# A change to a kernel

A Trainium2 kernel in raw Bass for eight cores. Each change is traced through the code before it is run; then its result is given, and at the end why.

## The inputs

From the reference program:

~~~python
kernel_name = 'mk_xattn_ffn_d1_seqx_r4_6da7fd'
~~~

The reference program's inputs, by name, type and shape, before any split over the cores:

~~~text
x: float32 [16, 256, 512]
ctx_2048: float32 [16, 256, 512]
mask_Bx1x2048_fk1: float32 [16, 1, 512]
L0_xattn_Wq: float32 [256, 256]
L0_xattn_bq: float32 [256]
L0_xattn_Wk: float32 [256, 256]
L0_xattn_bk: float32 [256]
L0_xattn_Wv: float32 [256, 256]
L0_xattn_bv: float32 [256]
L0_ffn_lut: float32 [16]
L0_ffn_gate_idx: int32 [1376, 512]
L0_ffn_up_idx: int32 [1376, 512]
L0_ffn_down_idx: int32 [512, 1376]
~~~

## The kernel

This version passes the check below. Parts that the changes do not touch are left out, as marked.

~~~python
import math
from contextlib import ExitStack
import concourse.bass as bass
from concourse import mybir
ALU = mybir.AluOpType
ACT = mybir.ActivationFunctionType
X = mybir.AxisListType.X
F32 = mybir.dt.float32
F16 = mybir.dt.float16
BF16 = mybir.dt.bfloat16
F32R = mybir.dt.float32r
I32 = mybir.dt.int32
U32 = mybir.dt.uint32
U16 = mybir.dt.uint16
F8 = mybir.dt.float8e4
P = 128
CORES = 8
BATCHES, C, T = 16, 256, 512
B = BATCHES // CORES
H, D = 16, 16
INTER, LUT = 1376, 16
# ... lines 22 to 25 left out
WCOLS = DOWN0 + IT * T
Q = 32
LQ = LUT // 4
GROUP = 512
GROUPS = -(-WCOLS // GROUP)
LOOKS = 2 * GROUPS
# ... lines 32 to 38 stand in the diff
SLOTS = 3
QPART = (0, 0, 1)
# ... lines 41 to 47 stand in the diff
KMASK = (0, 1, 0, 1)
MAXROW = 4 * 14 + EXTRA
HIGH = 0xFFFFF000
# ... lines 51 to 56 left out
STEPS = 16
PAIRS = 2
TURNS = PAIRS * STEPS
# ... lines 60 to 73 stand in the diff
    if b == 0 and m < len(FIRST_STEPS):
        made += [("step", b, n) for n in FIRST_STEPS[m]]
    elif m + LEAD < TURNS:
# ... lines 77 to 90 stand in the diff
BY_DVE = [e for e in RING if e[0] not in ("ks", "qs")]
def looks_at(b, m):
    return [n for n in range(LOOKS) if LOOK_TURN[n] == b * TURNS + m]
# ... lines 94 to 100 stand in the diff
    return spread_turn(k // 2) - 2 + k % 2
def wait(eng, sem, value):
    if value > 0:
        eng.wait_ge(sem, value)
def settle(eng, sem):
    eng.sem_inc(sem, 1)
# ... lines 107 to 113 stand in the diff
    with ExitStack() as keep:
        w = keep.enter_context(nc.sbuf_tensor("w", [P, 2, WCOLS], F16))
# ... lines 116 to 124 stand in the diff
    def sb_in(some, name, shape, dt=F32):
        return some.enter_context(nc.sbuf_tensor(name, shape, dt))
    def sem(name):
        return st.enter_context(nc.semaphore(name))
    qs = sb("qs", [P, 2, 4, T])
    ks = sb("ks", [P, 2, 4, T])
    vt = sb("vt", [P, 2, 2, 4, 8, DW])
    with ExitStack() as early:
        zero = sb_in(early, "zero", [P, 4, T])
# ... lines 134 to 148 stand in the diff
    diag = sb("diag", [P, 2, LQ, Q], F16)
    eye = sb("eye", [P, Q])
    weight = sb("weight", [P, 2])
    bits16 = sb("bits16", [P, 2], U16)
    lut_q = sb("lut_q", [P, 3, LQ])
    pick = sb("pick", [P, 4])
    picked = sb("picked", [P, LQ, 4])
# ... lines 156 to 161 stand in the diff
    mv = sb("mv", [P, 2, 2])
# ... lines 163 to 166 left out
    mt = sb("mt", [16, 2, 2, P])
# ... lines 168 to 177 left out
        qp = sb_in(some, "qp", [P, 2, T])
        kp = sb_in(some, "kp", [P, 2, T])
# ... lines 180 to 197 left out
        ps_j = some.enter_context(nc.psum_tensor("ps_j", [P, 512], F32))
        ps_t = some.enter_context(nc.psum_tensor("ps_t", [P, 2, 512], F32))
        ps_o = some.enter_context(nc.psum_tensor("ps_o", [P, 512], F32))
# ... lines 201 to 207 left out
    bias_in = sem("bias_in")
# ... lines 209 to 211 left out
    ring_out = sem("ring_out")
    ring_act = sem("ring_act")
    hold_done = sem("hold_done")
# ... lines 215 to 219 left out
    mask_in = sem("mask_in")
    mrow_out = sem("mrow_out")
    blank_out = sem("blank_out")
# ... lines 223 to 233 stand in the diff
    mb_in = sem("mb_in")
    idx_in = [sem("idx_in%d" % r) for r in range(IDXS)]
# ... lines 236 to 238 left out
    rstd_rdy = sem("rstd_rdy")
# ... lines 240 to 246 stand in the diff
    mask_set = [sem("mask_set%d" % s) for s in range(4)]
    t_done = sem("t_done")
# ... lines 249 to 254 stand in the diff
    tm_in = sem("tm_in")
# ... lines 256 to 287 left out
    def by_dma(b, s):
# ... lines 289 to 295 stand in the diff
        if e in HELD:
            eng.wait_ge(hold_done, HELD.index(e) + 1)
        else:
            eng.wait_ge(ring_done, PLACE[e] + 1)
    def drained(eng, e):
        if e in HELD:
            eng.wait_ge(hold_out, HELD.index(e) + 1)
        elif e in BY_ACT:
            eng.wait_ge(ring_act, BY_ACT.index(e) + 1)
        else:
            eng.wait_ge(ring_out, BY_DVE.index(e) + 1)
# ... lines 307 to 315 stand in the diff
        wait(eng, hot_rdy, 2 * (j - 1))
        settle(eng, settled)
# ... lines 318 to 320 left out
    def spread_mask(eng, b, s):
        for side, dst in ((0, qs), (1, ks)):
            rows = mask_rows[bass.ds(b, 1), side, :, :].rearrange("o s t -> (o s) t")
            eng.dma_start(dst[EXTRA:P:4, s // 2, 2 * (s % 2):2 * (s % 2) + 2, :],
                          rows.unsqueeze(1).to_broadcast([2 * D, 2, T])).then_inc(mask_set[s], 16)
    def make_words(eng, k):
        j, at = k // 2, k % 2 * GROUP
        n = group_width(k)
        eng.wait_ge(idx_in[k % IDXS], 16 * (k // IDXS + 1))
        if j >= 2 and k % 2 == 0:
            eng.wait_ge(spread_in[j % REPS], 64 * (j // REPS))
        eng.activation(words[:, j % 2, at:at + n], idx_sb[:, k % IDXS, 0:n], ACT.Exp, scale=LN2).then_inc(words_rdy, 1)
# ... lines 333 to 340 stand in the diff
            def load_rows(b):
                sp.dma_start(xn[:], x[bass.ds(b, 1), :, :].rearrange("o (p t) f -> p (o t) f", p=P)
                             ).then_inc(rows_in, 16)
            def load_context(b, par):
                sp.dma_start(cm[:], ctx[bass.ds(b, 1), :, :].rearrange("o (p t) f -> p (o t) f", p=P)
                             ).then_inc(ctx_in, 16)
                sp.dma_start(mb[:, par, :], mask[bass.ds(b, 1), 0, :].to_broadcast([P, T])).then_inc(mb_in, 16)
            def stack(b, s, readers):
                half, g2 = s // 2, s % 2
                for which, name in enumerate("kq" if b == 0 else "qk"):
                    dst, parts = {"q": (qs, QPART), "k": (ks, KPART)}[name]
# ... lines 352 to 355 left out
                    for slot in range(SLOTS):
                        sp.dma_start(dst[slot:P:4, half, 2 * g2:2 * g2 + 2, :],
                                     src[64 * g2:64 * g2 + 64, parts[slot], :]).then_inc(stack_in[s], 16)
            def gather(b, s):
# ... lines 360 to 365 stand in the diff
                for i in range(4):
# ... lines 367 to 411 stand in the diff
                    if turn == 18 and last:
# ... lines 413 to 420 stand in the diff
            batches(body)
            gather(B, 0)
            for n in range(NG):
                if n + 1 < NG:
                    load_group(n + 1)
                for t in range(GTT):
                    for c, cols in enumerate(down_columns(n, t)):
                        sp.wait_ge(f_res_rdy, n * GTT + (t + 1) + c)
                        settle(sp, settled)
                        sp.dma_start(out[n, t * P:(t + 1) * P, cols], res[:, t, cols]).then_inc(f_stored[t], 16)
            sp.wait_ge(f_stored[0], 16 * NG)
            sp.wait_ge(f_stored[1], 16 * (NG + 1))
# ... lines 433 to 441 stand in the diff
                               pattern=[[-1, P]], channel_multiplier=1).then_inc(ident_rdy, 1)
            pool.dma_start(mask_sq[:], mask.rearrange("b o (j p) -> (b o j) p", p=P)).then_inc(mask_sq_in, 16)
# ... lines 444 to 446 left out
            for base, slot in ((SEL2, 0), (SEL2, 1), (SEL1, 0)):
# ... lines 448 to 454 stand in the diff
            pool.memset(vt[:, :, :, :, :, D:DW], 1.0).then_inc(ones_rdy, 1)
# ... lines 456 to 458 left out
            def load_indices(k):
                wait(pool, words_rdy, k - IDXS + 1)
                pool.dma_start(idx_sb[:, k % IDXS, 0:group_width(k)], idx[:, k * GROUP:k * GROUP + group_width(k)]
                               ).then_inc(idx_in[k % IDXS], 16)
# ... lines 463 to 466 left out
            def mask_values(b, par, half):
                drained(pool, ("v", b, half))
                drained(pool, ("mask", 0, 0))
                pool.tensor_tensor(vt[:, par, half, :, :, 0:D], vt[:, par, half, :, :, 0:D],
                                   mcol[:, b, :].unsqueeze(2).unsqueeze(3).to_broadcast([P, 4, 8, D]), ALU.mult
                                   ).then_inc(v_rdy, 1)
            pool.wait_ge(half_rdy, 1)
# ... lines 474 to 488 stand in the diff
                settle(pool, settled)
                pool.dma_start(den_rows[half, :, :].rearrange("h (c t) -> (h c) t", t=64),
# ... lines 491 to 518 left out
            def load_tm(b, par):
                m8 = mask[bass.ds(b, 1), 0, :].rearrange("o (c t) -> o c t", t=64)
                pool.dma_start(tm[:, par, :], m8.to_broadcast([8, 8, 64])).then_inc(tm_in, 16)
            def body(b, par, last=False):
# ... lines 523 to 530 stand in the diff
                        settle(pool, settled)
                        spread_mask(pool, b + 1 if turn > 0 else b, s % 4)
# ... lines 533 to 548 left out
            pool.wait_ge(stored, 16 * 2 * B)
            for n in range(1, NG):
                f_inv_std(n)
# ... lines 552 to 558 stand in the diff
                act.wait_ge(pv_done, n * 4 + 4)
# ... lines 560 to 563 left out
                act.activation(o_sb[:, p2, :], ps_o[:], ACT.Copy).then_inc(o_rdy, 1)
            def load_weight(name, half):
                w_sb, of = {"q": (wq_sb, wq), "k": (wk_sb, wk)}[name]
# ... lines 567 to 585 stand in the diff
            load_weight("k", 1)
            load_weight("q", 1)
            act.dma_start(wv_sb[:], wv.rearrange("(p k) o -> p k o", p=P)).then_inc(wv_in, 16)
            act.dma_start(bv_b[:], bv.to_broadcast([P, C])).then_inc(bv_in, 16)
            def body(b, par, last=False):
                for m in range(TURNS):
# ... lines 592 to 595 left out
                    act.wait_ge(t_done, b * TURNS + (m + 1))
                    if pp == 0:
# ... lines 598 to 603 stand in the diff
                        act.activation(w[:, part, k * GROUP:k * GROUP + group_width(k)], ps_j[:, 0:group_width(k)],
                                       ACT.Copy).then_inc(look_out, 1)
                    if not last and m - 1 in NEXT_JOBS and NEXT_JOBS[m - 1] in "qk":
                        which = "qk".index(NEXT_JOBS[m - 1])
                        raise_part(("qk"[which], b + 1, m // (TURNS // 2)))
# ... lines 609 to 633 stand in the diff
                    act.wait_ge(turned, n * GTT + (t + 1))
# ... lines 635 to 638 left out
            def group(n, par, last=False):
                for i in range(IT):
# ... lines 641 to 643 left out
                    act.activation(sil[0:w, i % 2, :], ps_g[0:w, i % 2, 0:GT], ACT.Silu,
                                   scale=scales[0:w, 0:1]).then_inc(sil_rdy, 1)
# ... lines 646 to 650 left out
        def _(dve):
            links = [0]
            def link(ins):
                links[0] += 1
                ins.then_inc(dv, 1)
# ... lines 656 to 661 stand in the diff
                    ins = dve.bn_stats(stats[:, t, :], xn[:, t, :])
                link(ins)
                settle(dve, settled)
                for t in range(2):
                    ins = dve.bn_aggr(mv[:, t, :], stats[:, t, :])
                link(ins)
                dve.tensor_scalar(ve[:], mv[:, :, 1], EPS, None, ALU.add).then_inc(var_rdy, 1)
            def normalise(b):
                dve.wait_ge(rstd_rdy, b + 1)
                for t in range(2):
                    ins = dve.tensor_scalar(xn[:, t, :], xn[:, t, :], mv[:, t, 0:1], rstd[:, t:t + 1],
                                            ALU.subtract, ALU.mult)
                ins.then_inc(xn_rdy, 1)
            def full(e):
# ... lines 676 to 682 stand in the diff
                bias = b_sb[:, half:half + 1] if name == "q" else b_sb[:, 2 + half:3 + half]
                if (b, half) == (1, 0):
                    drained(dve, (name + "s", 0, 1))
                if (b, half) == (1, 1):
                    for s in range(2):
# ... lines 688 to 694 stand in the diff
                full(e)
                wait(dve, pv_done, (b - 1) * 16)
                dve.wait_ge(bv_in, 16)
                dve.tensor_tensor(vt[:, par, half, :, :, 0:D],
                                  place_of(e).rearrange("p (j h d) -> p j h d", j=4, d=D),
                                  bv_b[:, half * P:(half + 1) * P].rearrange("p (h d) -> p h d", d=D)
                                  .unsqueeze(1).to_broadcast([P, 4, 8, D]), ALU.add
                                  ).then_inc(hold_out if e in HELD else ring_out, 1)
# ... lines 703 to 709 stand in the diff
                                         op0=ALU.mult, op1=ALU.subtract).then_inc(ring_out, 1)
            def maxima(b, n):
                s, col = n // QTURNS, n % QTURNS
                full(("step", b, n))
                dve.tensor_reduce(mx[:, s % 2, col:16:8], place_of(("step", b, n)), X, ALU.max).then_inc(ring_out, 1)
            def hot(k, t):
# ... lines 716 to 744 left out
            def table_pick():
                dve.wait_ge(ident_rdy, 2)
# ... lines 747 to 752 stand in the diff
            def table_parts():
                link(dve.reciprocal(lt[:, 3:4], lt[:, 2:3]))
                link(dve.tensor_scalar(lt[:, 4:5], lt[:, 3:4], 2.0 ** 8, None, ALU.mult))
                link(dve.tensor_scalar(lut_q[:, 0, :], lut_q[:, 0, :], lt[:, 4:5], None, ALU.mult))
                link(dve.tensor_copy(lut16[:], lut_q[:, 0, :]))
                link(dve.tensor_copy(lut_q[:, 1, :], lut16[:]))
                link(dve.tensor_tensor(lut_q[:, 2, :], lut_q[:, 0, :], lut16[:], ALU.subtract))
            def table_unscale():
                link(dve.tensor_scalar(scales[:, 0:1], lt[:, 2:3], 2.0 ** -19, None, ALU.mult))
                link(dve.tensor_scalar(scales[:, 1:2], lt[:, 3:4], 2.0 ** -24, None, ALU.mult))
                link(dve.tensor_scalar(lt[:, 5:6], lt[:, 2:3], lt[:, 2:3], None, ALU.mult))
                link(dve.tensor_scalar(lt[:, 6:7], lt[:, 5:6], lt[:, 2:3], None, ALU.mult))
                link(dve.tensor_scalar(scales[:, 2:3], lt[:, 6:7], 2.0 ** -3, None, ALU.mult))
            def table_weights():
                for col, of in ((0, (64.0, 32.0, 8.0, 0.5)), (1, (2056.0, 4112.0, 8224.0, 16448.0))):
                    link(dve.tensor_scalar(weight[:, col:col + 1], pick[:, 0:1], of[0], None, ALU.mult))
                    for a in range(1, 4):
                        link(dve.scalar_tensor_tensor(out=weight[:, col:col + 1], in0=pick[:, a:a + 1], scalar=of[a],
                                                      in1=weight[:, col:col + 1], op0=ALU.mult, op1=ALU.add))
                for k in range(2):
# ... lines 773 to 824 stand in the diff
# ... lines 825 to 833 left out
            def parts(n, par):
# ... lines 835 to 849 left out
            def body(b, par, last=False):
                for m in range(TURNS):
                    for name, of, n in entries_of(b, m):
                        if name == "step":
                            maxima(of, n)
# ... lines 855 to 861 stand in the diff
                        which = "qk".index(NEXT_JOBS[m - 2])
                        cut_high(("qk"[which], b + 1, m // (TURNS // 2)), 4 * b + 4 + 2 * (m // (TURNS // 2)) + which)
                    for k in range(1, GROUPS):
# ... lines 865 to 873 stand in the diff
# ... lines 874 to 883 left out
            def group(n, par, last=False):
# ... lines 885 to 901 left out
                for t in range(GTT):
                    wait(dve, f_stored[t % 2], n * 16)
                    for c, cols in enumerate(down_columns(n, t)):
                        dve.wait_ge(down_done, n * GTT + (t + 1) + c)
                        dve.scalar_tensor_tensor(out=res[:, t % 2, cols], in0=down_place(t, cols),
                                                 scalar=scales[:, 2:3], in1=xg[:, par, t, cols],
                                                 op0=ALU.mult, op1=ALU.add).then_inc(f_res_rdy, 1)
            for n in range(NG):
# ... lines 910 to 916 stand in the diff
                if name == "q":
                    pe.wait_ge(xn_rdy, b + 1)
# ... lines 919 to 931 stand in the diff
                k, part = n // 2, n % 2
                wide = group_width(k)
# ... lines 934 to 939 stand in the diff
# ... lines 940 to 943 left out
            def pair_scores(ps, left, right, half, pair, at):
                for hp in range(2):
                    rows = slice(64 * hp, 64 * hp + 64)
                    ins = pe.matmul(ps[:, hp, :], left[rows, half, pair, at:at + P].bitcast(F32R),
# ... lines 948 to 958 stand in the diff
                        pe.matmul(ps[:, pair, :], sel[:, at:at + 2 * P:2].bitcast(F32R),
# ... lines 960 to 988 left out
            def values(b, par, g):
# ... lines 990 to 992 left out
                if j == 0:
                    wait(pe, o_rdy, b * 4 + s)
# ... lines 995 to 1001 stand in the diff
                                    probs[:, g % 2, i, :], start=(j == 0), stop=(j == 3))
# ... lines 1003 to 1018 stand in the diff
                    wait(pe, xt_rdy, n * GTT + (t - 1))
# ... lines 1020 to 1025 left out
            def body(b, par, last=False):
                for m in range(TURNS):
                    g, pp = m // PAIRS, m % PAIRS
# ... lines 1029 to 1035 stand in the diff
                                fill(e)
                        if g > 0:
# ... lines 1038 to 1044 stand in the diff
                    wait(pe, exp_done, b * TURNS + m)
                    pair_scores(ps_t, ks, qs, half, 2 * g2 + pp, j * P).then_inc(t_done, 1)
# ... lines 1047 to 1093 left out
def kernel(x, ctx_2048, mask_Bx1x2048_fk1, L0_xattn_Wq, L0_xattn_bq, L0_xattn_Wk, L0_xattn_bk, L0_xattn_Wv,
# ... lines 1095 to 1105 left out
    def by_row(v):
        v = a(v)
# ... lines 1108 to 1115 stand in the diff
    split = {"x": a(x), "ctx": a(ctx_2048), "mask": a(mask_Bx1x2048_fk1)}
# ... lines 1117 to 1124 left out
~~~

## The check

Each version is built for the chip and then run in the instruction-level simulator with its race detector on. The run must end, and the outputs must be finite and agree with the reference within bounds. A version can fail by a data race, a semaphore race, a deadlock, NaN or inf, wrong values, a read of memory that it has not written, or a refusal by the build. The simulator fills memory that was never written with NaN and refuses most reads of bytes that still belong to an earlier tile. The race detector takes semaphore waits and drains, with what follows from them, as order. Queue order serves between TensorE's matmuls and transposes, except in the row-tile case below; on another engine it does not order a compute instruction's write after an earlier compute instruction's read, whatever the distance. It also counts as data races, when nothing orders them, two engines on one PSUM bank and 32-partition quadrant, reads included; two matmuls from different row tiles of one tiling mode into one bank and quadrant; and two Pool instructions in which different Q7 cores both read or both write the same 16 partitions, the cores being counted from each operand's start partition. A wait on an engine's compute instruction covers its earlier compute instructions. Most reads of SBUF or PSUM bytes last written under another tensor's name are refused, padding included.

## Change 1, to the kernel above

~~~diff
--- before.py
+++ after.py
@@ -32,7 +32,7 @@
 REPS = 2
 WIDE = 2 * GROUP
 IDXS = 3
-FIRST_GROUPS = 6
+FIRST_GROUPS = 4
 NEG = 1.0e6
 LN2 = math.log(2.0)
 EPS = 1e-5
@@ -41,7 +41,7 @@
 KPART = (1, 0, 0)
 SEL2, SEL1, MSEL = 8, 528, 1056
 SEL_AT = {"q": (SEL2, SEL1 - 4), "k": (SEL2 - 2, SEL1)}
-WARM = 32
+WARM, KEEP = 28, (0, 3, 5)
 EXTRA = 3
 MASKS = 4
 QMASK = (0, 0, 1, 1)
@@ -60,14 +60,17 @@
 QTURNS = TURNS // 4
 LEAD = 11
 RINGS = 2
-FIRST_STEPS = ((8,), (9,), (10, 11), (12, 13), (14, 15))
-NEXT_JOBS = {4: "v", 7: "q", 9: "k", 19: "v", 23: "q", 25: "k"}
-MAX_TURNS = (5, 13, 21, 29)
-LOOK_TURN = [1 + n * (B * TURNS - 3) // (LOOKS - 1) for n in range(LOOKS)]
+FIRST_STEPS = ((8,), (9,), (10,), (11, 12), (13, 14), (15,), (16,), (17,), (18, 19))
+EARLY = 6
+V_LATE = 4
+NEXT_JOBS = {9: "q", 11: "k", 13: "v", 19: "v", 23: "q", 25: "k"}
+MAX_TURNS = ((6, 13, 21, 29), (5, 13, 21))
+FIRST_LOOKS = (2, 4, 6, 7)
+LOOK_TURN = list(FIRST_LOOKS) + [8 + n * (B * TURNS - 10) // (LOOKS - len(FIRST_LOOKS) - 1) for n in range(LOOKS - len(FIRST_LOOKS))]
 def first_entries():
     steps = [("step", 0, n) for n in range(QTURNS)]
     stacks = [(name, 0, s) for s in range(2) for name in ("ks", "qs")]
-    return [("mask", 0, 0), ("k", 0, 0), ("q", 0, 0)] + stacks[0:2] + steps + [("max", 0, 0)] + stacks[2:4]
+    return [("k", 0, 0), ("q", 0, 0)] + stacks[0:2] + steps + [("max", 0, 0), ("mask", 0, 0)] + stacks[2:4]
 def entries_of(b, m):
     last = b == B - 1
     made = []
@@ -77,14 +80,16 @@
         made.append(("step", b, m + LEAD))
     elif not last:
         made.append(("step", b + 1, m + LEAD - TURNS))
-    if m in MAX_TURNS and not (last and m == MAX_TURNS[-1]):
-        s = MAX_TURNS.index(m) + 1
+    if m in MAX_TURNS[b]:
+        s = MAX_TURNS[b].index(m) + 1
         made.append(("max", b + s // 4, s % 4))
+    if b == 0 and m == V_LATE:
+        made.append(("v", 0, 1))
     if m in NEXT_JOBS and not last:
         made.append((NEXT_JOBS[m], b + 1, m // (TURNS // 2)))
     return made
 FIRST = first_entries()
-HELD = [("k", 0, 1), ("q", 0, 1), ("v", 0, 0), ("v", 0, 1)]
+HELD = [("k", 0, 1), ("q", 0, 1), ("v", 0, 0)]
 RING = FIRST + [e for b in range(B) for m in range(TURNS) for e in entries_of(b, m)]
 PLACE = {e: i for i, e in enumerate(RING)}
 BY_ACT = [e for e in RING if e[0] in ("ks", "qs")]
@@ -94,7 +99,7 @@
 def group_width(k):
     return min(GROUP, WCOLS - k * GROUP)
 def hot_turn(k, t):
-    return LOOK_TURN[2 * k - 3] + 1 + t if k > 1 else t
+    return (LOOK_TURN[2 * k - 3] + 1 + t) if k > 1 else 1 + 2 * k + k * t
 def spread_turn(j):
     return hot_turn(2 * j - 3, 1) + 1
 def words_turn(k):
@@ -107,7 +112,7 @@
 def batches(body):
     for b in range(B):
         body(b, b % 2, last=b == B - 1)
-def build(nc, x, ctx, mask, wq, bq, wk, bk, wv, bv, lut, idx, out):
+def build(nc, x, ctx, mask, wq, bqk, wk, wv, bv, lut, idx, out):
     xmid = nc.dram_tensor("xmid", [B, C, T], F32, kind="Internal").ap()
     mask_rows = nc.dram_tensor("mask_rows", [B, 2, 2 * D, T], F32, kind="Internal").ap()
     den_rows = nc.dram_tensor("den_rows", [2, H // 2, T], F32, kind="Internal").ap()
@@ -116,9 +121,9 @@
         scales = keep.enter_context(nc.sbuf_tensor("scales", [P, 4], F32))
         ident16 = keep.enter_context(nc.sbuf_tensor("ident16", [P, P], F16))
         with ExitStack() as st:
-            layer(nc, st, x, ctx, mask, wq, bq, wk, bk, wv, bv, lut, idx, xmid, mask_rows, den_rows,
+            layer(nc, st, x, ctx, mask, wq, bqk, wk, wv, bv, lut, idx, xmid, mask_rows, den_rows,
                   w, scales, ident16, out)
-def layer(nc, st, x, ctx, mask, wq, bq, wk, bk, wv, bv, lut, idx, xmid, mask_rows, den_rows,
+def layer(nc, st, x, ctx, mask, wq, bqk, wk, wv, bv, lut, idx, xmid, mask_rows, den_rows,
           w, scales, ident16, out):
     def sb(name, shape, dt=F32):
         return st.enter_context(nc.sbuf_tensor(name, shape, dt))
@@ -134,15 +139,18 @@
         picks = sb_in(early, "picks", [P, 4, T])
     probs = sb("probs", [P, 2, 4, T])
     mb = sb("mb", [P, 2, T])
+    mshift = sb("mshift", [P, 2])
     mcol = sb("mcol", [P, 2, 4])
     mask_sq = sb("mask_sq", [B * 4, P])
     o_sb = sb("o_sb", [P, 2, T])
+    with ExitStack() as early:
+        nz = sb_in(early, "nz", [P, 2, T])
     num = sb("num", [P, 2, T])
+    mz = nz[:, 1, :]
     rows2 = sb("rows2", [P, 2, T])
     rb, xr = rows2[:, 0, :], rows2[:, 1, :]
     sel = picks[:, 0:3, :].rearrange("p a t -> p (a t)")
     msel = sel[:, MSEL:MSEL + 2 * P].rearrange("p (o r) -> p o r", o=2)
-    mz = picks[:, 3, :]
     den = sb("den", [64, 2, 64])
     rden = sb("rden", [64, 2, 64])
     tm = sb("tm", [64, 2, 64])
@@ -156,6 +164,7 @@
     ident = sb("ident", [P, P])
     b_sb = sb("b_sb", [P, 4])
     lut_b = sb("lut_b", [P, 3, LUT])
+    lutw = sb("lutw", [P, 2, LQ])
     lut16 = sb("lut16", [P, LQ], F16)
     lt = sb("lt", [P, 8])
     stats = sb("stats", [P, 2, 6])
@@ -223,11 +232,11 @@
     blank_rdy = sem("blank_rdy")
     ones_set = sem("ones_set")
     sel_rdy = sem("sel_rdy")
-    mparts_rdy = sem("mparts_rdy")
     ident_rdy = sem("ident_rdy")
     half_rdy = sem("half_rdy")
     ones_rdy = sem("ones_rdy")
     diag_rdy = sem("diag_rdy")
+    diag_set = sem("diag_set")
     dv = sem("dv")
     rows_in = sem("rows_in")
     ctx_in = sem("ctx_in")
@@ -240,7 +249,6 @@
     xn_rdy = sem("xn_rdy")
     raised = sem("raised")
     hi_rdy = sem("hi_rdy")
-    hi_out = sem("hi_out")
     mlow_rdy = sem("mlow_rdy")
     parts_rdy = sem("parts_rdy")
     stack_in = [sem("stack_in%d" % s) for s in range(4)]
@@ -249,6 +257,7 @@
     exp_done = sem("exp_done")
     pv_done = sem("pv_done")
     max_in = sem("max_in")
+    max0_in = sem("max0_in")
     hot_rdy = sem("hot_rdy")
     o_rdy = sem("o_rdy")
     gathered = [sem("gathered0"), sem("gathered1")]
@@ -289,7 +298,7 @@
         return b + 1 if s >= 2 else b
     def place_of(e):
         if e in HELD:
-            return (ps_t[:, 0, :], ps_t[:, 1, :], ps_j[:], ps_o[:])[HELD.index(e)]
+            return (ps_t[:, 0, :], ps_t[:, 1, :], ps_j[:])[HELD.index(e)]
         at = 2 * (PLACE[e] % RINGS)
         return ps_s[:, at:at + 2, :] if e[0] in ("step", "ks", "qs") else ps_s[:, at, :]
     def filled(eng, e):
@@ -307,9 +316,7 @@
     def parts_of(name, b, half):
         if (name, b, half) in HELD:
             return {"k": o_sb, "q": rows2}[name]
-        return {"k": (k0, kp)[b], "q": (q0, qp)[b]}[name]
-    def rows_of(name, b, half):
-        return {"k": o_sb, "q": rows2}[name] if (name, b, half) in FIRST else parts_of(name, b, half)
+        return {"k": kp, "q": qp}[name]
     def spread_words(eng, j):
         n = min(WIDE, WCOLS - j * WIDE)
         eng.wait_ge(words_rdy, min(2 * j + 2, GROUPS))
@@ -333,8 +340,13 @@
     def cut_low(eng, e, cuts):
         low = parts_of(*e)[:, 1, :]
         eng.wait_ge(hi_rdy, cuts + 1)
-        eng.tensor_tensor(low.bitcast(F32R) if e in FIRST else low, rows_of(*e)[:, 1, :], rows_of(*e)[:, 0, :],
-                          ALU.subtract).then_inc(parts_rdy, 1)
+        eng.tensor_tensor(low, low, parts_of(*e)[:, 0, :], ALU.subtract).then_inc(parts_rdy, 1)
+    def max_rows(eng, n):
+        half, g2 = n % 4 // 2, n % 2
+        drained(eng, ("max", n // 4, n % 4))
+        for part in range(2):
+            eng.dma_start(qs[MAXROW + 4 * part:P:64, half, 2 * g2:2 * g2 + 2, :],
+                          mt[:, g2, part, :]).then_inc(max_in if n else max0_in, 16)
     with nc.Block() as block:
         @block.sync
         def _(sp):
@@ -360,6 +372,8 @@
                 if 4 * b + s == 0:
                     return
                 half, g2 = ((s - 1) % 4) // 2, (s - 1) % 2
+                if 4 * b + s == 1:
+                    sp.wait_ge(mrow_out, 16 * (2 * MASKS + B))
                 sp.wait_ge(o_rdy, b * 4 + s)
                 settle(sp, settled)
                 wait(sp, res_rdy, b * 2 + (-2, -1, -1, 0)[s])
@@ -367,45 +381,28 @@
                     sp.dma_start(num[64 * g2 + 16 * i:64 * g2 + 16 * i + 16, half, :],
                                  o_sb[32 * i:32 * i + 16, g2, :]).then_inc(gathered[g2], 16)
                 sp.dma_start(den[32 * g2:32 * g2 + 32, half, :], o_sb[D:P:32, g2, :]).then_inc(gathered[g2], 16)
-            def max_rows(n, half, g2):
-                drained(sp, ("max", n // 4, n % 4))
-                for part in range(2):
-                    sp.dma_start(qs[MAXROW + 4 * part:P:64, half, 2 * g2:2 * g2 + 2, :],
-                                 mt[:, g2, part, :]).then_inc(max_in, 16)
             load_rows(0)
             load_context(0, 0)
-            sp.wait_ge(mparts_rdy, 1)
-            sp.wait_ge(blank_out, 16)
-            for b in range(B):
-                sp.dma_start(mask_rows[b, 1, :, :].rearrange("(h j) t -> h j t", j=D)[:, 14:16, :],
-                             mz[4:6, :].unsqueeze(1).to_broadcast([2, 2, T])).then_inc(mrow_out, 16)
-            for side in range(2):
-                for j in range(MASKS):
-                    at = 32 * (2 * side + (QMASK, KMASK)[side][j])
-                    sp.dma_start(mask_rows[:, side, j:2 * D:D, :],
-                                 mz[at:at + B, :].unsqueeze(1).to_broadcast([B, 2, T])).then_inc(mrow_out, 16)
             for j in range(REPS):
                 spread_words(sp, j)
-            max_rows(0, 0, 0)
             sp.wait_ge(hold_done, 2)
             load_rows(1)
+            max_rows(sp, 0)
             stack(0, 2, 0)
-            sp.wait_ge(hold_done, len(HELD))
-            load_context(1, 1)
             def load_group(n):
                 sp.wait_ge(stored, (n + 1) * 32)
                 settle(sp, settled)
                 sp.dma_start(xg[:, n % 2, :, :], group_rows(xmid, n)).then_inc(x_sem[n % 2], 16)
             def body(b, par, last=False):
                 for turn in range(TURNS):
-                    if turn == 2 * (1 - b):
+                    if turn == 0:
                         stack(b, 3, b * TURNS)
+                    if turn == V_LATE + 1 and not last:
+                        filled(sp, ("v", 0, 1))
+                        load_context(1, 1)
                     if turn in (2, 10, 18, 26):
                         gather(b, turn // QTURNS)
-                    if turn in (6, 14, 22):
-                        s = turn // QTURNS + 1
-                        max_rows(b * 4 + s, s // 2, s % 2)
-                    if turn == 12 and not last:
+                    if turn == 14 and not last:
                         stack(b + 1, 0, b * TURNS + QTURNS)
                     if turn == 17 and not last:
                         stack(b + 1, 1, b * TURNS + 2 * QTURNS)
@@ -413,8 +410,6 @@
                         load_group(0)
                     if turn == 28 and not last:
                         stack(b + 1, 2, b * TURNS + 3 * QTURNS)
-                    if turn == 30 and not last:
-                        max_rows(b * 4 + 4, 0, 0)
                     for j in range(REPS, -(-GROUPS // 2)):
                         if spread_turn(j) == b * TURNS + turn:
                             spread_words(sp, j)
@@ -433,9 +428,6 @@
         @block.gpsimd
         def _(pool):
             pool.memset(zero[:, 0, :], 0.0).then_inc(blank_rdy, 1)
-            pool.wait_ge(ones_set, 1)
-            for b in range(B):
-                pool.dma_start(num[b:P:32, 0, :], mask[b, :, :].to_broadcast([4, T])).then_inc(mask_in, 16)
             pool.memset(ident[:], 0.0).then_inc(ident_rdy, 1)
             pool.wait_ge(ident_rdy, 1)
             pool.affine_select(out=ident[:], in_=ident[:], compare_op=ALU.not_equal, fill=1.0, base=0,
@@ -448,7 +440,7 @@
                 pool.tensor_copy(sel[:, base:base + 4 * P].rearrange("p (x s c) -> p x s c", s=SLOTS + 1, c=2)[:, :, slot, :].bitcast(F32R),
                                  ident[:].rearrange("p (x c) -> p x c", c=2)).then_inc(sel_rdy, 1)
             slot3 = msel.rearrange("p o (h d s) -> p o h d s", h=2, s=SLOTS + 1)
-            for side, rows, row in ((0, slice(0, 2), 0), (0, slice(2, 4), 32), (1, slice(0, 4, 2), 64),
+            for side, rows, row in ((0, slice(0, 2), 0), (0, slice(2, 4), 64), (1, slice(0, 4, 2), 32),
                                     (1, slice(1, 4, 2), 96), (1, slice(14, 16), 2)):
                 pool.tensor_copy(slot3[:, side, :, rows, SLOTS].bitcast(F32R),
                                  ident[:, row:row + 1].unsqueeze(2).to_broadcast([P, 2, 2])).then_inc(sel_rdy, 1)
@@ -474,15 +466,28 @@
             inv_std(0)
             pool.wait_ge(ctx_in, 16)
             pool.dma_start(mask_rows.rearrange("b s j t -> (b s j) t"), zero[:, 0, :]).then_inc(blank_out, 16)
-            for k in range(5):
+            for k in range(IDXS):
+                load_indices(k)
+            pool.wait_ge(mlow_rdy, 1)
+            pool.wait_ge(blank_out, 16)
+            for b in range(B):
+                pool.dma_start(mask_rows[b, 1, :, :].rearrange("(h j) t -> h j t", j=D)[:, 14:16, :],
+                               mz[4:6, :].unsqueeze(1).to_broadcast([2, 2, T])).then_inc(mrow_out, 16)
+            for side in range(2):
+                for j in range(MASKS):
+                    at = 32 * side + 64 * (QMASK, KMASK)[side][j]
+                    pool.dma_start(mask_rows[:, side, j:2 * D:D, :],
+                                   mz[at:at + B, :].unsqueeze(1).to_broadcast([B, 2, T])).then_inc(mrow_out, 16)
+            for k in range(IDXS, FIRST_GROUPS):
                 load_indices(k)
             pool.wait_ge(mrow_out, 16 * (2 * MASKS + B))
             for s in (2, 3):
                 spread_mask(pool, 0, s)
-            for k in range(5, FIRST_GROUPS + IDXS):
+            for k in range(FIRST_GROUPS, FIRST_GROUPS + IDXS):
                 load_indices(k)
             mask_values(0, 0, 0)
-            mask_values(0, 0, 1)
+            for cuts, e in enumerate(HELD[:2]):
+                cut_low(pool, e, 2 + cuts)
             def send_inverse(b, half):
                 u = b * 2 + half
                 pool.wait_ge(rden_rdy, u + 1)
@@ -523,8 +528,12 @@
                 for turn in range(TURNS):
                     if turn == 0:
                         load_tm(b, par)
-                    if turn == 5 and not last:
+                    if turn == 7 and not last:
                         inv_std(b + 1)
+                    if b == 0 and turn == V_LATE + 1:
+                        mask_values(0, 0, 1)
+                    if turn - 1 in MAX_TURNS[b]:
+                        max_rows(pool, b * 4 + MAX_TURNS[b].index(turn - 1) + 1)
                     if turn % QTURNS == 0 and (b > 0 if turn == 0 else not last):
                         s = turn // QTURNS - 1
                         pool.wait_ge(t_done, b * TURNS + turn)
@@ -552,7 +561,7 @@
         @block.scalar
         def _(act):
             def raise_part(e):
-                rows = rows_of(*e)
+                rows = parts_of(*e)
                 drained(act, e)
                 act.activation(rows[:, 0, :], rows[:, 1, :], ACT.Copy, scale=NEAREST).then_inc(raised, 1)
             def take_out(n, p2, before):
@@ -567,19 +576,24 @@
                 cols = slice(half * P, (half + 1) * P)
                 act.dma_start(w_sb[:, :, cols], of[:, cols].rearrange("(p k) o -> p k o", p=P)
                               ).then_inc(weight_in[(name, half)], 16)
-            def copy_high(e, cuts):
-                act.wait_ge(hi_rdy, cuts + 1)
-                act.activation(parts_of(*e)[:, 0, :].bitcast(F32R), rows_of(*e)[:, 0, :], ACT.Copy).then_inc(hi_out, 1)
+            def make_diagonals():
+                act.wait_ge(diag_set, 1)
+                for part in range(2):
+                    for t in range(LQ):
+                        ins = act.activation(diag[:, part, t, :], eye[:], ACT.Copy, scale=lutw[:, part, t:t + 1])
+                ins.then_inc(diag_rdy, 1)
             def take_stack(e):
                 name, _, s = e
                 filled(act, e)
                 act.activation({"ks": ks, "qs": qs}[name][:, s // 2, 2 * (s % 2):2 * (s % 2) + 2, :].bitcast(F32R),
                                place_of(e), ACT.Copy).then_inc(ring_act, 1)
+            load_weight("k", 0)
+            act.wait_ge(ones_set, 1)
+            for b in range(B):
+                act.dma_start(num[b:P:32, 0, :], mask[b, :, :].to_broadcast([4, T])).then_inc(mask_in, 16)
+            load_weight("q", 0)
+            act.dma_start(b_sb[:], bqk).then_inc(bias_in, 16)
             act.dma_start(lut_b[:, 0, :], lut.to_broadcast([P, LUT])).then_inc(small_in, 16)
-            load_weight("q", 0)
-            load_weight("k", 0)
-            act.dma_start(b_sb[:, 0:2], bq).then_inc(bias_in, 16)
-            act.dma_start(b_sb[:, 2:4], bk).then_inc(bias_in, 16)
             act.wait_ge(half_rdy, 1)
             act.activation(lt[:, 7:8], mhalf[:, 0:1], ACT.Exp)
             act.wait_ge(rows_in, 16)
@@ -598,6 +612,8 @@
                         wait(act, pv_done, b * 16 + (g - 1))
                     act.activation(probs[:, g % 2, 2 * pp:2 * pp + 2, :], ps_t[:], ACT.Exp,
                                    scale=0.25).then_inc(exp_done, 1)
+                    if b == 0 and m == 0:
+                        take_stack(("qs", 0, 1))
                     for n in looks_at(b, m):
                         act.wait_ge(look_done, n + 1)
                         k, part = n // 2, n % 2
@@ -609,25 +625,19 @@
                     for k in range(FIRST_GROUPS, GROUPS):
                         if words_turn(k) == b * TURNS + m:
                             make_words(act, k)
-            act.wait_ge(mlow_rdy, 1)
-            act.activation(mz.bitcast(F32R), num[:, 1, :], ACT.Copy).then_inc(mparts_rdy, 1)
             raise_part(("k", 0, 0))
-            copy_high(("k", 0, 0), 0)
             raise_part(("q", 0, 0))
-            copy_high(("q", 0, 0), 1)
             take_stack(("ks", 0, 0))
-            make_words(act, 0)
+            for k in range(2):
+                make_words(act, k)
             take_stack(("qs", 0, 0))
-            for k in range(1, 4):
+            for k in range(2, 4):
                 make_words(act, k)
+            make_diagonals()
+            take_stack(("ks", 0, 1))
             for e in HELD[:2]:
                 raise_part(e)
-            for e in FIRST[-2:]:
-                take_stack(e)
-            for k in range(4, FIRST_GROUPS):
-                make_words(act, k)
             act.wait_ge(blank_out, 16)
-            act.wait_ge(mrow_out, 16 * (2 * MASKS + B))
             batches(body)
             def take_turned(n, par):
                 for t in range(GTT):
@@ -656,6 +666,9 @@
                 dve.wait_ge(dv, links[0])
             dve.memset(num[:, 0, :], 1.0).then_inc(ones_set, 1)
             dve.memset(mhalf[:], -0.5).then_inc(half_rdy, 1)
+            for col, keys in ((0, -1.0), (1, 4.0 * NEG)):
+                for row, value in ((0, float(col)), (32, keys), (64, float(col)), (96, keys)):
+                    dve.memset(mshift[row:row + 32, col:col + 1], value)
             def norm_stats(b):
                 dve.wait_ge(rows_in, (b + 1) * 16)
                 for t in range(2):
@@ -676,7 +689,7 @@
                 filled(dve, e)
             def cut_high(e, cuts):
                 dve.wait_ge(raised, cuts + 1)
-                dve.tensor_scalar(rows_of(*e)[:, 0, :].bitcast(U32), rows_of(*e)[:, 0, :].bitcast(U32), HIGH, None,
+                dve.tensor_scalar(parts_of(*e)[:, 0, :].bitcast(U32), parts_of(*e)[:, 0, :].bitcast(U32), HIGH, None,
                                   ALU.bitwise_and).then_inc(hi_rdy, 1)
             def take_rows(b, par, half, name):
                 e = (name, b, half)
@@ -688,7 +701,7 @@
                         dve.wait_ge(stack_in[s], NSTACK)
                 full(e)
                 dve.wait_ge(mb_in, 16 * (b + 1))
-                dve.scalar_tensor_tensor(out=rows_of(*e)[:, 1, :], in0=place_of(e), scalar=bias, in1=mb[:, par, :],
+                dve.scalar_tensor_tensor(out=parts_of(*e)[:, 1, :], in0=place_of(e), scalar=bias, in1=mb[:, par, :],
                                          op0=ALU.add, op1=ALU.mult).then_inc(hold_out if e in HELD else ring_out, 1)
             def take_v(b, par, half):
                 e = ("v", b, half)
@@ -703,7 +716,9 @@
             def take_max(b, s):
                 rows = place_of(("max", b, s))[0:16, 0:P]
                 full(("max", b, s))
-                wait(dve, max_in, (b * 4 + s - 1) * 32)
+                if (b, s) == (0, 2):
+                    dve.wait_ge(max0_in, 32)
+                wait(dve, max_in, (b * 4 + s - 2) * 32)
                 link(dve.tensor_scalar(mt[:, s % 2, 0, :].bitcast(U32), rows.bitcast(U32), 0x80000000, HIGH,
                                        ALU.bitwise_xor, ALU.bitwise_and))
                 dve.scalar_tensor_tensor(out=mt[:, s % 2, 1, :], in0=rows, scalar=-1.0, in1=mt[:, s % 2, 0, :],
@@ -747,6 +762,7 @@
                 link(dve.tensor_copy(ident16[:], ident[:]))
                 link(dve.tensor_reduce(eye[:], ident[:].rearrange("p (q a) -> p q a", a=4), X, ALU.add))
                 link(dve.tensor_reduce(pick[:], ident[:].rearrange("p (q a) -> p a q", a=4), X, ALU.add))
+            def table_picked():
                 link(dve.tensor_tensor(picked[:], lut_b[:, 0, :].rearrange("p (t a) -> p t a", a=4),
                                        pick[:].unsqueeze(1).to_broadcast([P, LQ, 4]), ALU.mult))
                 link(dve.tensor_reduce(lut_q[:, 0, :], picked[:], X, ALU.add))
@@ -773,52 +789,43 @@
                     ins = dve.tensor_copy(bits16[:, k:k + 1], weight[:, 1:2])
                 link(ins)
             def table_diagonals():
-                for part in range(2):
-                    for t in range(LQ):
-                        ins = dve.tensor_scalar(diag[:, part, t, :], eye[:], lut_q[:, 1 + part, t:t + 1],
-                                                weight[:, 0:1], ALU.mult, ALU.mult)
-                ins.then_inc(diag_rdy, 1)
-            def mask_parts():
+                dve.tensor_scalar(lutw[:], lut_q[:, 1:3, :], weight[:, 0:1], None, ALU.mult).then_inc(diag_set, 1)
+            def mask_high():
                 rows = num[:, 0, :]
                 dve.wait_ge(mask_in, 16 * B)
-                link(dve.tensor_scalar(rows[64:P, :], rows[64:P, :], -1.0, 4.0 * NEG, ALU.add, ALU.mult))
-                cut = num[:, 1, :]
-                link(dve.tensor_scalar(cut.bitcast(U32), rows.bitcast(U32), HIGH, None, ALU.bitwise_and))
-                for low in (32, 96):
-                    ins = dve.tensor_tensor(cut[low:low + 32, :], rows[low:low + 32, :], cut[low:low + 32, :],
-                                            ALU.subtract)
-                ins.then_inc(mlow_rdy, 1)
+                link(dve.tensor_scalar(rows, rows, mshift[:, 0:1], mshift[:, 1:2], ALU.add, ALU.mult))
+                link(dve.tensor_scalar(num[:, 1, :].bitcast(U32), rows.bitcast(U32), HIGH, None, ALU.bitwise_and))
+            def mask_low():
+                dve.tensor_tensor(num[64:P, 1, :], num[64:P, 0, :], num[64:P, 1, :], ALU.subtract).then_inc(mlow_rdy, 1)
+            table_pick()
+            table_weights()
+            norm_stats(0)
+            mask_high()
+            normalise(0)
+            mask_low()
+            dve.wait_ge(bias_in, 16)
+            take_rows(0, 0, 0, "k")
             table_scale()
-            mask_parts()
-            table_pick()
-            norm_stats(0)
-            table_parts()
-            full(("mask", 0, 0))
-            dve.tensor_copy(mcol[:].rearrange("p b j -> p (b j)"), place_of(("mask", 0, 0))[:, 0:B * 4]
-                            ).then_inc(ring_out, 1)
-            normalise(0)
-            table_unscale()
-            table_weights()
-            dve.wait_ge(bias_in, 32)
-            take_rows(0, 0, 0, "k")
             cut_high(("k", 0, 0), 0)
             cut_low(dve, ("k", 0, 0), 0)
             take_rows(0, 0, 0, "q")
+            table_picked()
             cut_high(("q", 0, 0), 1)
             cut_low(dve, ("q", 0, 0), 1)
+            table_parts()
             table_diagonals()
             for n in range(QTURNS):
                 maxima(0, n)
             take_max(0, 0)
+            full(("mask", 0, 0))
+            dve.tensor_copy(mcol[:].rearrange("p b j -> p (b j)"), place_of(("mask", 0, 0))[:, 0:B * 4]
+                            ).then_inc(ring_out, 1)
             for e in HELD[:2]:
                 take_rows(0, 0, 1, e[0])
             take_v(0, 0, 0)
             for cuts, e in enumerate(HELD[:2]):
                 cut_high(e, 2 + cuts)
-                cut_low(dve, e, 2 + cuts)
-            for t in range(2):
-                hot(0, t)
-            take_v(0, 0, 1)
+            table_unscale()
             def f_norm(n, par):
                 dve.wait_ge(x_sem[par], (n // 2 + 1) * 16)
                 for t in range(GTT):
@@ -855,7 +862,7 @@
                         elif name == "max":
                             take_max(of, n)
                         elif name == "v":
-                            take_v(of, 1 - par, n)
+                            take_v(of, of % 2, n)
                         else:
                             take_rows(of, 1 - par, n, name)
                     if not last and m - 2 in NEXT_JOBS and NEXT_JOBS[m - 2] in "qk":
@@ -865,9 +872,9 @@
                         for t in range(2):
                             if hot_turn(k, t) == b * TURNS + m:
                                 hot(k, t)
-                    if m == 3 and not last:
+                    if m == 6 and not last:
                         norm_stats(b + 1)
-                    if m == 6 and not last:
+                    if m == 8 and not last:
                         normalise(b + 1)
                     if m == 9 and b > 0:
                         masked_inverse(b - 1, 1 - par, 1)
@@ -910,7 +917,7 @@
                 group(n, n % 2, last=n == NG - 1)
         @block.tensor
         def _(pe):
-            def project(name, b, half):
+            def project(name, b, half, pieces=(0, 1)):
                 ps = place_of((name, b, half))
                 cols = slice(half * P, (half + 1) * P)
                 pe.wait_ge(wv_in if name == "v" else weight_in[(name, half)], 16)
@@ -919,13 +926,13 @@
                 else:
                     pe.wait_ge(ctx_in, 16 * (b + 1))
                 if name == "v":
-                    for j in range(4):
+                    for j in [2 * piece + i for piece in pieces for i in range(2)]:
                         for t in range(2):
                             ins = pe.matmul(ps[:, j * P:(j + 1) * P], cm[:, t, j * P:(j + 1) * P],
                                             wv_sb[:, t, cols], start=t == 0, stop=t == 1)
                 else:
                     w_sb, src = (wq_sb, xn) if name == "q" else (wk_sb, cm)
-                    for t in range(2):
+                    for t in pieces:
                         ins = pe.matmul(ps, w_sb[:, t, cols], src[:, t, :], start=t == 0, stop=t == 1)
                 return ins
             def look_up(n):
@@ -934,6 +941,7 @@
                 wait(pe, look_out, n)
                 if n == 0:
                     drained(pe, ("v", 0, 0))
+                    pe.wait_ge(diag_rdy, 1)
                 pe.wait_ge(hot_rdy, k + 1)
                 for e in range(LQ):
                     for g in range(4):
@@ -948,11 +956,10 @@
                                     right[rows, half, pair, :].bitcast(F32R), start=True, stop=True)
                 return ins
             def stack_pairs(ps, name, s):
-                parts = parts_of(name, 0, s // 2)
+                parts = {"k": k0, "q": q0}[name]
                 pe.wait_ge(sel_rdy, 1 + 3 + 5)
-                pe.wait_ge(mparts_rdy, 1)
+                pe.wait_ge(mlow_rdy, 1)
                 pe.wait_ge(parts_rdy, 1 + (name == "q"))
-                pe.wait_ge(hi_out, 1 + (name == "q"))
                 for pair in range(2):
                     for part, base in enumerate(SEL_AT[name]):
                         at = base + 2 * P * (s % 2) + pair
@@ -995,7 +1002,6 @@
                 if g % 8 == 0:
                     pe.wait_ge(v_rdy, b * 2 + half + 1)
                 if b == 0 and g == 0:
-                    drained(pe, ("v", 0, 1))
                     pe.wait_ge(ones_rdy, 1)
                 for i in range(4):
                     ins = pe.matmul(ps_o[32 * i:32 * i + DW, :], vt[:, par, half, j, h0 + i, :],
@@ -1003,16 +1009,20 @@
                 ins.then_inc(pv_done, 1)
             pe.wait_ge(blank_rdy, 1)
             zeros = zero[:, 0, :].bitcast(BF16)
-            for _ in range(WARM):
-                pe.matmul(ps_j[:], zeros[:, 0:P], zeros[:, 0:T], start=True, stop=True)
-            for e in FIRST:
+            def keep_warm(times):
+                for _ in range(times):
+                    pe.matmul(ps_o[:], zeros[:, 0:P], zeros[:, 0:T], start=True, stop=True)
+            keep_warm(WARM)
+            for n, e in enumerate(FIRST):
                 fill(e)
-                if e[0] == "step" and e[2] in (1, 3, 5):
-                    held = HELD[e[2] // 2]
-                    project(*held).then_inc(hold_done, 1)
-            project(*HELD[3]).then_inc(hold_done, 1)
+                if n < len(KEEP):
+                    keep_warm(KEEP[n])
+                if e[0] == "step" and 1 <= e[2] <= 2 * len(HELD):
+                    held, piece = HELD[(e[2] - 1) // 2], (e[2] - 1) % 2
+                    ins = project(*held, pieces=(piece,))
+                    if piece == 1:
+                        ins.then_inc(hold_done, 1)
             pe.wait_ge(hold_out, 2)
-            pe.wait_ge(diag_rdy, 1)
             def turn_rows(n, par):
                 for t in range(GTT):
                     pe.wait_ge(xh_rdy, (n * GTT + (t + 1)) * 2)
@@ -1029,7 +1039,7 @@
                     s, j = g // 4, g % 4
                     half, g2 = s // 2, s % 2
                     made = entries_of(b, m)
-                    early = b == 0 and m < len(FIRST_STEPS)
+                    early = b == 0 and m < EARLY
                     if m % QTURNS == 0:
                         if not early:
                             for e in made:
@@ -1038,7 +1048,9 @@
                             values(b, par, g - 1)
                         elif b > 0:
                             values(b - 1, 1 - par, STEPS - 1)
-                        pe.wait_ge(max_in, (b * 4 + (s + 1)) * 32)
+                        if b * 4 + s == 0:
+                            pe.wait_ge(max0_in, 32)
+                        wait(pe, max_in, (b * 4 + s) * 32)
                     if m % QTURNS > 0 and not early:
                         for e in made:
                             fill(e)
@@ -1108,8 +1120,9 @@
         return v.reshape(4, 2, 2, D, -1).transpose(0, 2, 3, 1, 4).reshape(v.shape)
     idx = np.concatenate([tiles(L0_ffn_gate_idx), tiles(L0_ffn_up_idx), tiles(L0_ffn_down_idx)], axis=1)
     shared = {
-        "wq": c(by_row(L0_xattn_Wq).T), "bq": c(by_row(L0_xattn_bq).reshape(2, P).T),
-        "wk": c(by_row(L0_xattn_Wk).T), "bk": c(by_row(L0_xattn_bk).reshape(2, P).T),
+        "wq": c(by_row(L0_xattn_Wq).T),
+        "bqk": c(np.concatenate([by_row(v).reshape(2, P).T for v in (L0_xattn_bq, L0_xattn_bk)], axis=1)),
+        "wk": c(by_row(L0_xattn_Wk).T),
         "wv": c(a(L0_xattn_Wv).T), "bv": c(a(L0_xattn_bv).reshape(1, C)),
         "lut": c(a(L0_ffn_lut).reshape(1, LUT)), "idx": c(idx.reshape(4, Q, WCOLS).transpose(1, 0, 2).reshape(P, WCOLS)),
     }
~~~

### Trace

1. Hunks in order.
- Constants: FIRST_GROUPS 6→4, WARM 28, KEEP, EARLY, V_LATE, new FIRST_STEPS, NEXT_JOBS, MAX_TURNS, LOOK_TURN.
- `("mask",0,0)` moves behind the first max; `("v",0,1)` leaves HELD for the ring at turn 4; `hot_turn` changes.
- `bq`/`bk` merge into `bqk`. New `mshift`, `lutw`, and `nz` in a closed early stack in front of `num`. `mz` becomes `nz[:, 1, :]`.
- Semaphores: `mparts_rdy`, `hi_out` go; `diag_set`, `max0_in` come.
- `place_of` loses ps_o. `parts_of` returns kp/qp for non-held rows; `rows_of` goes.
- SP loses the mask-row DMAs and most `max_rows`; Pool gains them plus two `cut_low`.
- ACT gains `make_diagonals` and the mask loads, and loses `copy_high` and the copy into `mz`.
- DVE prologue is reordered, mask arithmetic is now one pass with `mshift`, and both `hot(0, t)` calls go.
- PE: `project` takes pieces, warm matmuls go to ps_o, `stack_pairs` reads k0/q0 directly, max waits are split.
- Host: concatenated biases.

2. Ring order. FIRST is k, q, ks0, qs0, 8 steps, max, mask, ks1, qs1. DVE takes 8 maxima, then max, then mask: same order. ACT takes ks0, qs0, ks1, and qs1 inside body at m=0. BY_ACT order is ks0, qs0, ks1, qs1, which agrees. Step 8..19 for m=0..8: (8),(9),(10),(11,12),(13,14),(15),(16),(17),(18,19), then m=9 gives m+LEAD=20. No step is missed.

3. Biases. One DMA raises `bias_in` to 16, and DVE has `dve.wait_ge(bias_in, 16)`. The four columns are q halves then k halves, and `take_rows` uses 0..1 for q, 2..3 for k. This closes.

4. `mshift`. Is its scalar read ordered after the memsets? The `link` waits of `table_pick` and `table_weights` lie between and cover earlier DVE instructions. Values: rows 0-31 and 64-95 get (+0, ×1), rows 32-63 and 96-127 get (−1, ×4e6). The low parts are rows 64-127, and the DMA source `at = 32 * side + 64 * part` gives 0, 64, 32, 96. `slot3` uses the same rows. The arithmetic is consistent.

5. Max semaphores. n=0 raises `max0_in` to 32; n≥1 raises `max_in` by 32 each. PE at quarter q=4b+s waits 32 on `max0_in` for 0 and 32q on `max_in` afterwards, all previous DMAs. Batch 0 issues at 6, 13, 21, 29, giving n=1..4; batch 1 at 5, 13, 21, giving 5..7. DVE at (0,2) waits `max0_in` 32, and (0,3) waits 32 on `max_in`. Could a later DMA meet it? n=2's DMA is issued only after `drained` for max 2. At (0,3) that drain is already past, so up to 64 can be under way, and the wait for 32 could be met by mixed increments. PE's wait for `max_in` 32 at quarter 1 precedes its quarter-1 work, including the fill of the later max entry at turn 13, so n=2 starts after n=1 landed. That closes it.

6. Who writes `mz`? Old code had ACT write `mz.bitcast(F32R)` in picks. Now `nz = sb_in(early, "nz", [P, 2, T])` is allocated, its stack closes, and `num = sb("num", [P, 2, T])` of equal size takes those bytes. Writers of that area in the prologue: DVE memset on `num[:, 0, :]`, ACT's DMAs into `num[b:P:32, 0, :]`, `mask_high` into `num[:, 0, :]` and `num[:, 1, :]`, `mask_low` into `num[64:P, 1, :]`. Not one printed line writes under `nz`.

7. Among the readers of `nz`: the Pool DMAs `mz[4:6, :]` and `mz[at:at + B, :]`, after `pool.wait_ge(mlow_rdy, 1)`. The order is there, but the name is not: the bytes were last written as `num` and are read as `nz`. The check refuses exactly that. The old ACT copy supplied both the F32R output and its own name, and it is gone. The read happens in the prologue on every schedule.

8. The same question for k0/q0. `take_rows`, `raise_part`, `cut_high` and `cut_low` all go through `parts_of`, so ("k",0,0) is written into kp, ("q",0,0) into qp. `stack_pairs` reads `{"k": k0, "q": q0}[name]`. The declarations of k0 and q0 are left out. If they share bytes with kp/qp, the read is under another name; if they do not, those bytes have no visible writer. `copy_high`, which wrote k0 as F32R, and the F32R form of `cut_low` were removed. Both cases are a refused read. The waits `sel_rdy`, `mlow_rdy`, `parts_rdy` only order it.

9. Is `hot(0, t)` still issued? The prologue calls are deleted. In `body` the loop remains `for k in range(1, GROUPS):`. The new `hot_turn` gives turn 1 for k=0, yet k=0 is never tried; k=1 gives turns 3 and 4. PE's `look_up(0)`, scheduled at turn 2, has `pe.wait_ge(hot_rdy, k + 1)`, that is 1. DVE can reach `hot(1, ...)` at turn 3 only after `maxima(0, 11)` and `maxima(0, 12)`, which PE fills at its turn 3. If the look stands inside PE's turn 2, PE waits on DVE and DVE on PE. The placing line is left out, but `hot_rdy` is a group short in any case, so the final look cannot be met. This is a second fault, a hang inside the body, much later than steps 7 and 8.

10. Diagonals. DVE writes `lutw` and increments `diag_set`; ACT waits, makes `diag`, increments `diag_rdy`; PE waits on it in `look_up(0)`. `parts_rdy` reaches 2 for the first rows and 4 with Pool's two `cut_low` calls, and Pool waits `hi_rdy` 3 and 4. The operands are SBUF, legal for Pool. Closed.

11. Warm matmuls in ps_o. The zero operand is written by Pool before `blank_rdy`. ps_o is next written by `values` on the same TensorE queue, and ACT reads it only after `pv_done`. No collision appears.

12. Weighing. Two faults stand: prologue reads under names that did not write the bytes (nz, k0, q0), met on every schedule before the body, and the missing `hot(0, t)`, which would hang the body. The refused reads come first. The forecast is a refused read, in Pool's mask-row DMA or the first `stack_pairs` matmul; a hang is the alternative if such aliasing were accepted.

Verdict before the run: it reads memory that it has not written, or goes out of bounds (chance of passing: 3 in 100).

### Result

The version read memory that it had not written, or went out of bounds.

~~~text
RuntimeError: Attempt to read data for sbuf tensor nz (id: 20) accessed memory that's potentially conflicting with
  - num (line 129, 
~~~

## Trying a fix

Step 7 found it: the message's `nz` is what Pool or PE reads through `mz`, and `num` is the name that wrote those bytes. The message is cut after "line 129,". Steps 8 and 9 name two more slips: `k0`/`q0` lost their writers, and `hot(0, t)` is never issued. All three are mended.

~~~diff
--- before.py
+++ after.py
@@ -147,5 +147,5 @@
         nz = sb_in(early, "nz", [P, 2, T])
     num = sb("num", [P, 2, T])
-    mz = nz[:, 1, :]
+    mz = nz[:, 0, :]
     rows2 = sb("rows2", [P, 2, T])
     rb, xr = rows2[:, 0, :], rows2[:, 1, :]
@@ -238,4 +238,6 @@
     diag_rdy = sem("diag_rdy")
     diag_set = sem("diag_set")
+    mparts_rdy = sem("mparts_rdy")
+    hi_out = sem("hi_out")
     dv = sem("dv")
     rows_in = sem("rows_in")
@@ -317,5 +319,7 @@
         if (name, b, half) in HELD:
             return {"k": o_sb, "q": rows2}[name]
-        return {"k": kp, "q": qp}[name]
+        return {"k": (k0, kp)[b], "q": (q0, qp)[b]}[name]
+    def rows_of(name, b, half):
+        return {"k": o_sb, "q": rows2}[name] if (name, b, half) in FIRST else parts_of(name, b, half)
     def spread_words(eng, j):
         n = min(WIDE, WCOLS - j * WIDE)
@@ -341,5 +345,6 @@
         low = parts_of(*e)[:, 1, :]
         eng.wait_ge(hi_rdy, cuts + 1)
-        eng.tensor_tensor(low, low, parts_of(*e)[:, 0, :], ALU.subtract).then_inc(parts_rdy, 1)
+        eng.tensor_tensor(low.bitcast(F32R) if e in FIRST else low, rows_of(*e)[:, 1, :], rows_of(*e)[:, 0, :],
+                          ALU.subtract).then_inc(parts_rdy, 1)
     def max_rows(eng, n):
         half, g2 = n % 4 // 2, n % 2
@@ -469,5 +474,5 @@
             for k in range(IDXS):
                 load_indices(k)
-            pool.wait_ge(mlow_rdy, 1)
+            pool.wait_ge(mparts_rdy, 1)
             pool.wait_ge(blank_out, 16)
             for b in range(B):
@@ -562,5 +567,5 @@
         def _(act):
             def raise_part(e):
-                rows = parts_of(*e)
+                rows = rows_of(*e)
                 drained(act, e)
                 act.activation(rows[:, 0, :], rows[:, 1, :], ACT.Copy, scale=NEAREST).then_inc(raised, 1)
@@ -577,4 +582,7 @@
                 act.dma_start(w_sb[:, :, cols], of[:, cols].rearrange("(p k) o -> p k o", p=P)
                               ).then_inc(weight_in[(name, half)], 16)
+            def copy_high(e, cuts):
+                act.wait_ge(hi_rdy, cuts + 1)
+                act.activation(parts_of(*e)[:, 0, :].bitcast(F32R), rows_of(*e)[:, 0, :], ACT.Copy).then_inc(hi_out, 1)
             def make_diagonals():
                 act.wait_ge(diag_set, 1)
@@ -626,6 +634,10 @@
                         if words_turn(k) == b * TURNS + m:
                             make_words(act, k)
+            act.wait_ge(mlow_rdy, 1)
+            act.activation(mz.bitcast(F32R), num[:, 1, :], ACT.Copy).then_inc(mparts_rdy, 1)
             raise_part(("k", 0, 0))
+            copy_high(("k", 0, 0), 0)
             raise_part(("q", 0, 0))
+            copy_high(("q", 0, 0), 1)
             take_stack(("ks", 0, 0))
             for k in range(2):
@@ -690,5 +702,5 @@
             def cut_high(e, cuts):
                 dve.wait_ge(raised, cuts + 1)
-                dve.tensor_scalar(parts_of(*e)[:, 0, :].bitcast(U32), parts_of(*e)[:, 0, :].bitcast(U32), HIGH, None,
+                dve.tensor_scalar(rows_of(*e)[:, 0, :].bitcast(U32), rows_of(*e)[:, 0, :].bitcast(U32), HIGH, None,
                                   ALU.bitwise_and).then_inc(hi_rdy, 1)
             def take_rows(b, par, half, name):
@@ -702,5 +714,5 @@
                 full(e)
                 dve.wait_ge(mb_in, 16 * (b + 1))
-                dve.scalar_tensor_tensor(out=parts_of(*e)[:, 1, :], in0=place_of(e), scalar=bias, in1=mb[:, par, :],
+                dve.scalar_tensor_tensor(out=rows_of(*e)[:, 1, :], in0=place_of(e), scalar=bias, in1=mb[:, par, :],
                                          op0=ALU.add, op1=ALU.mult).then_inc(hold_out if e in HELD else ring_out, 1)
             def take_v(b, par, half):
@@ -869,5 +881,5 @@
                         which = "qk".index(NEXT_JOBS[m - 2])
                         cut_high(("qk"[which], b + 1, m // (TURNS // 2)), 4 * b + 4 + 2 * (m // (TURNS // 2)) + which)
-                    for k in range(1, GROUPS):
+                    for k in range(GROUPS):
                         for t in range(2):
                             if hot_turn(k, t) == b * TURNS + m:
@@ -959,6 +971,7 @@
                 parts = {"k": k0, "q": q0}[name]
                 pe.wait_ge(sel_rdy, 1 + 3 + 5)
-                pe.wait_ge(mlow_rdy, 1)
+                pe.wait_ge(mparts_rdy, 1)
                 pe.wait_ge(parts_rdy, 1 + (name == "q"))
+                pe.wait_ge(hi_out, 1 + (name == "q"))
                 for pair in range(2):
                     for part, base in enumerate(SEL_AT[name]):
~~~

The ACT copy writes `mz` as `nz` in row 0, after `mlow_rdy` covers every DVE use of `num[:, 0, :]`; Pool and PE then wait for `mparts_rdy`. `k0` and `q0` regain both writers and `hi_out`, and `hot(0, t)` falls on turn 1, before look 0 at turn 2. Risks are a race or deadlock from the new schedule in left-out lines, such as the early fills or SP's stack waits, since the first fault stopped the run before them. Chance of passing: 62 in 100.

The patched version passed the check.

The run confirms the three mends together; none was tested alone, and the patched version was not run on a chip. The patch cures the fault and keeps the new schedule, but takes back one part of the change: ACT again makes the copy into `mz` and both `copy_high` copies. ACT also waits for `mlow_rdy`, so for all of the mask arithmetic, before its first `raise_part`. That the new schedule holds in left-out lines was a guess, which the pass bears out.

## Why change 1 failed

The rule comes from the stated check: most reads of bytes last written under another tensor's name are refused, whatever semaphore orders them. Before the change ACT's copy wrote `mz` under its own name, in `picks`, and `copy_high` and `cut_low` wrote `k0` and `q0`.

The missing `hot(0, t)` falls under a second rule: a count that is waited for must be reached by increments that can still be issued. The two prologue calls met it before the change.

If `nz` and `num` start at one address, as their equal shapes and places make likely, the `nz` read alone would find the intended values on a chip, so only the checker objects (not run). The missing first `hot` is a real fault. The `k0`/`q0` reads are one too unless those tensors lie exactly on `kp`/`qp`, which the left-out declarations do not show. No run tested either alone.

The trace in hindsight. The forecast was right. Steps 6 and 7 decided it.

Step 5 is false in "Batch 0 issues at 6, 13, 21, 29": those are the turns of the max entries. Pool tests `turn - 1 in MAX_TURNS[b]`, so the DMAs go at 7, 14, 22, 30, and in batch 1 at 6, 14, 22. Its conclusion stands.

The result settles the overlap that step 6 inferred. Step 8 rests on left-out declarations of `k0` and `q0`; its two cases leave out a third, that they are plain views of `kp` and `qp`, which would not be refused for the name. Step 9 rests partly on the unseen place of the look and on the left-out body of `hot`. The failing run reached neither. The patched version has neither fault: `parts_of` picks `k0`/`q0` again for batch 0, and the loop is `range(GROUPS)`, so `hot(0, t)` runs at turn 1.

To carry over. When a change moves a view onto a tensor whose stack closes before another takes its bytes, check that the last write to those bytes before each read through the view is made under the view's own name. A semaphore that orders the other tensor's write does not satisfy this check.
